# A change to a kernel

A Trainium2 kernel in raw Bass. Each change is traced through the code before it is run; then its result is given, and at the end why.

## The inputs

From the reference program:

~~~python
kernel_name = 'mk_hybrid_d1_jaxref_r8_30f164'
~~~

The reference program's inputs, by name, type and shape:

~~~text
L0_attn_a_x: float32 [8, 256, 128]
L0_attn_a_Qw: float32 [128, 128]
L0_attn_a_Kw: float32 [128, 128]
L0_attn_a_Vw: float32 [128, 128]
L0_attn_b_W_DQ: float32 [64, 8]
L0_attn_b_W_UQ: float32 [8, 64]
L0_attn_b_W_DKV: float32 [128, 8]
L0_attn_b_W_UKV: float32 [16, 128]
L0_attn_b_W_QR: float32 [64, 8]
L0_attn_b_W_KR: float32 [64, 8]
L0_attn_b_W_O: float32 [8, 8]
L0_attn_b_q_norm_w: float32 [8]
L0_attn_b_k_norm_w: float32 [8]
L0_ffn_ln1_g: float32 [128]
L0_ffn_ln1_b: float32 [128]
L0_ffn_ln2_g: float32 [128]
L0_ffn_ln2_b: float32 [128]
L0_ffn_wq: float32 [128, 128]
L0_ffn_bq: float32 [128]
L0_ffn_wk: float32 [128, 128]
L0_ffn_bk: float32 [128]
L0_ffn_wv: float32 [128, 128]
L0_ffn_bv: float32 [128]
L0_ffn_wo: float32 [128, 128]
L0_ffn_bo: float32 [128]
L0_ffn_gate_w: float32 [128, 8]
L0_ffn_gate_b: float32 [8]
L0_ffn_w1: float32 [8, 128, 512]
L0_ffn_b1: float32 [8, 512]
L0_ffn_w2: float32 [8, 512, 128]
L0_ffn_b2: float32 [8, 128]
~~~

## The kernel

This version passes the check below. Parts that the changes do not touch are left out, as marked.

~~~python
from contextlib import ExitStack
import concourse.bass as bass
from concourse import mybir
F32 = mybir.dt.float32
BF16 = mybir.dt.bfloat16
I32 = mybir.dt.int32
ALU = mybir.AluOpType
ACT = mybir.ActivationFunctionType
AX_X = mybir.AxisListType.X
P = 128
B, S = 8, 256
T = B * S
NT = T // P
CH = 512
NC = T // CH
H, DH = 16, 8
E, F = 8, 512
FC = F // P
NR = NT + E - 1
ROWS = 9 * DH
AUG = ROWS + 2
ROW = P + 1
SLOTS = 3
SLOT = H * S
LN_EPS = 1e-5
RMS_EPS = 1.1920929e-07
NEG = -1e30
HEAD_SCALE = DH ** -0.5
PB = P * S
QPARTS = 5
def at_least(eng, sem, count):
    if isinstance(count, int) and count <= 0:
        return
    eng.wait_ge(sem, count)
def hybrid_block_kernel(nc, a, out):
    ctx = ExitStack()
    with ctx:
        ctx.enter_context(nc.allow_non_contiguous_dma("small weights are laid out on load"))
        def sb(name, shape, dt=F32):
            return ctx.enter_context(nc.sbuf_tensor(name, shape, dt))
        def sems(prefix, names):
            each = {n: ctx.enter_context(nc.semaphore(prefix + "_" + n)) for n in names.split()}
            return each
        q_parts = nc.dram_tensor("q_parts", (B, QPARTS, P * S), BF16, kind="Internal")
        k_parts = nc.dram_tensor("k_parts", (B, 3, P * S), BF16, kind="Internal")
        routed_x = [nc.dram_tensor(f"routed_x{i}", (NR * P, ROW), F32, kind="Internal") for i in range(2)]
        moe_out = nc.dram_tensor("moe_out", (T + NR * P, P), F32, kind="Internal")
        X = sb("X", [P, T])
        HAT = sb("HAT", [P, NT * ROW])
        U = sb("U", [P, T])
        V = sb("V", [P, T])
        XT = sb("XT", [P, T])
        QP = sb("QP", [P, 3 * T], BF16)
        KP = sb("KP", [P, 3 * T], BF16)
        QS = sb("QS", [P, SLOTS * SLOT], BF16)
        KS = sb("KS", [P, SLOTS * SLOT], BF16)
        VP = sb("VP", [P, 2 * H * 32])
        PR = sb("PR", [P, 8 * CH])
        OT = sb("OT", [P, S])
        RC = sb("RC", [P, S])
        RES = sb("RES", [P, 2 * CH])
        MN = sb("MN", [P, 2 * 2 * 8])
        MHI = sb("MHI", [8, 2 * S], BF16)
        MLO = sb("MLO", [8, 2 * S], BF16)
# ... lines 65 to 69 left out
        WN = RES[:, 0:2 * P]
        WQ, WK, WV, WO = (sb(n, [P, P]) for n in ("WQ", "WK", "WV", "WO"))
        GW = sb("GW", [P, E])
        GBR = sb("GBR", [P, E])
        BVR = sb("BVR", [P, P])
        BOR = sb("BOR", [P, P])
        COLS = sb("COLS", [P, 8])
        BQ, BK, G1, BE1, G2, BE2, QNW, KNW = (COLS[:, i:i + 1] for i in range(8))
        EPS = sb("EPS", [P, 2])
        TABLE = sb("TABLE", [P, 1])
        BDQK = sb("BDQK", [P, 2 * P])
        BDQ, BDK = BDQK[:, 0:P], BDQK[:, P:2 * P]
        BDG, BDV, BDO = (sb(n, [P, P]) for n in ("BDG", "BDV", "BDO"))
        SMALL = sb("SMALL", [P, 64])
        IDF = sb("IDF", [P, P])
        IDB = sb("IDB", [P, P], BF16)
        MSK = sb("MSK", [P, 2 * P], BF16)
        MSKT = sb("MSKT", [P, P], BF16)
        TRI = sb("TRI", [P, P], BF16)
        ONB = sb("ONB", [P, P], BF16)
        SELN = [sb(f"SELN{g}", [P, P]) for g in range(2)]
        SELD = [sb(f"SELD{g}", [P, P]) for g in range(2)]
        BLK = sb("BLK", [P, P])
        BLKP = sb("BLKP", [P, P])
        REV = sb("REV", [P, E])
        J128 = sb("J128", [P, NT])
        I24 = sb("I24", [P, NR])
        ST = sb("ST", [P, NT * 6])
        tok = {n: sb("t_" + n, [P, NT]) for n in ("a", "b", "mean", "var", "std", "rstd", "c", "rt", "nm", "rs")}
        R = {n: RES[:, i * P:(i + 1) * P] for i, n in enumerate(("lg", "eq", "hot", "cnt", "s0", "s1", "slot"))}
        HOTB = sb("HOTB", [P, NT * E], BF16)
        RT_ = {n: sb("r_" + n, [P, E]) for n in ("n", "m0", "m1", "base")}
        TOP = sb("TOP", [P, NT])
        SLF = sb("SLF", [P, NT])
        SLOTI = sb("SLOTI", [P, NT], I32)
        CMP = RC[:, 0:NR * E]
        EXF = sb("EXF", [P, NR])
        EXI = sb("EXI", [P, NR], I32)
        IDS = sb("IDS", [P, NR], I32)
        bank = [ctx.enter_context(nc.psum_tensor(f"bank{i}", [P, CH], F32)) for i in range(8)]
        QT = QS[:, 0:2 * T].bitcast(F32)
        KT = QS[:, 2 * T:4 * T].bitcast(F32)
        PA = PR[:, 0:2 * S]
        PT = PR[:, 2 * S:4 * S]
        SQ, TOK = ([PR[:, o + i * CH:o + (i + 1) * CH] for i in range(2)] for o in (0, 2 * CH))
        MS, SD, INV = ([PR[:, 4 * CH + o + i * 64:4 * CH + o + (i + 1) * 64] for i in range(2)] for o in (0, P, 2 * P))
        KW, KK = PR[:, 5 * CH:6 * CH], PR[:, 6 * CH:7 * CH]
        TWS = V
        XS = [PR[:, i * ROW:(i + 1) * ROW] for i in range(4)]
        XST, YS, W1S, MIDT = ([PR[:, 4 * ROW + o + i * w:4 * ROW + o + (i + 1) * w] for i in range(n)]
                              for o, w, n in ((0, P, 2), (2 * P, P, 4), (6 * P, F, 2), (14 * P, F, 2)))
        FILL = QP[:, 0:2 * NR * ROW].bitcast(F32)
        GATH = XT
        RAW = [RES[:, g * S:(g + 1) * S] for g in range(2)]
# ... lines 124 to 139 left out
        FFN, ATTN_B = "ffn", "attention b"
        LAYERS = (FFN, ATTN_B, FFN)
        EARLY = 12
        s_out = ctx.enter_context(nc.semaphore("s_out"))
        counts = {"dve": 0, "act": 0}
        def dve_then(dve, ins):
            counts["dve"] += 1
            ins.then_inc(step["dve"], 1)
            dve.wait_ge(step["dve"], counts["dve"])
        def phase_end(eng, own, k):
            eng.drain().then_inc(own, 1)
            for other in (ph["pe"], ph["act"], ph["dve"], ph["pool"], ph["sp"]):
                if other is not own:
                    eng.wait_ge(other, k)
        def clear(eng, phase):
            for sem in phase.values():
                eng.sem_clear(sem)
        def tile_(buf, t, n=1):
            return buf[:, t * P:(t + n) * P]
        def hat_(t):
            return HAT[:, t * ROW:t * ROW + P]
        def stats(dve, src, t):
            return dve.bn_stats(ST[:, 6 * t:6 * t + 6], tile_(src, t))
        def part(buf, c, i):
            return buf[:, 6 * c * S:6 * (c + 1) * S].rearrange("p (b i s) -> p b i s", i=3, s=S)[:, :, i, :]
        def halves(x):
            return x.rearrange("p (b s) -> p b s", s=S)
        def ln_dve(dve, s, src, twice, first=0):
            for t in range(first, NT):
                last = stats(dve, src, t)
            if first < NT:
                dve_then(dve, last)
            st = ST[:, :].rearrange("p (t k) -> p t k", k=6)
            me, ve, mo, vo = (st[:, :, i] for i in (1, 2, 4, 5))
            ta, tb, mean, var = (tok[n][:, :] for n in ("a", "b", "mean", "var"))
            dve.tensor_tensor(ta, me, mo, ALU.subtract)
            dve.tensor_tensor(tb, ve, vo, ALU.add)
            dve_then(dve, dve.tensor_tensor(mean, me, mo, ALU.add))
            dve.tensor_scalar(mean, mean, 0.5, None, ALU.mult)
            dve_then(dve, dve.tensor_tensor(ta, ta, ta, ALU.mult))
            dve_then(dve, dve.scalar_tensor_tensor(out=var, in0=ta, scalar=float(P // 4), in1=tb,
                                                   op0=ALU.mult, op1=ALU.add))
            dve.tensor_scalar(var, var, 1.0 / P, None, ALU.mult).then_inc(s["var"], 1)
            dve.wait_ge(s["std"], 1)
            rstd = tok["rstd"][:, :]
            dve_then(dve, dve.reciprocal(rstd, tok["std"][:, :]))
            scale = rstd
            if twice:
                dve_then(dve, dve.tensor_tensor(ta, var, rstd, ALU.mult))
                dve.tensor_tensor(ta, ta, rstd, ALU.mult).then_inc(s["var2"], 1)
                dve.wait_ge(s["std2"], 1)
                dve_then(dve, dve.reciprocal(tb, tok["c"][:, :]))
                scale = tok["rt"][:, :]
                dve_then(dve, dve.tensor_tensor(scale, tb, rstd, ALU.mult))
            for t in range(NT):
                dve.tensor_scalar(hat_(t), tile_(src, t), mean[:, t:t + 1], scale[:, t:t + 1],
                                  ALU.subtract, ALU.mult).then_inc(s["hat"], 1)
        def ln_act(act, s, twice):
            act.activation(TABLE[:, :], EPS[:, 0:1], ACT.Sqrt)
            act.wait_ge(s["var"], 1)
            act.activation(tok["std"][:, :], tok["var"][:, :], ACT.Sqrt, bias=EPS[:, 0:1]).then_inc(s["std"], 1)
            if twice:
                act.wait_ge(s["var2"], 1)
                act.activation(tok["c"][:, :], tok["a"][:, :], ACT.Sqrt, bias=EPS[:, 0:1]).then_inc(s["std2"], 1)
        def transpose_pe(pe, s):
            for c in range(NC):
                pe.wait_ge(s["hat"], 4 * c + 4)
                for i in range(4):
                    last = pe.transpose(bank[c][:, i * P:(i + 1) * P], hat_(4 * c + i), IDF[:, :])
                last.then_inc(s["xt_ps"], 1)
        def transpose_act(act, s, gain=None, bias=None):
            for c in range(NC):
                act.wait_ge(s["xt_ps"], c + 1)
                dst = XT[:, c * CH:(c + 1) * CH]
                if gain is None:
                    act.activation(dst, bank[c][:, :], ACT.Copy).then_inc(s["xt"], 1)
                else:
                    act.activation(dst, bank[c][:, :], ACT.Identity, scale=gain, bias=bias).then_inc(s["xt"], 1)
        def attn_a_pe(pe):
            s = pa
            transpose_pe(pe, s)
            for c in range(NC):
# ... lines 222 to 230 left out
                for i in range(4):
                    last = pe.matmul(bank[c][:, i * P:(i + 1) * P], tile_(XT, 4 * c + i), wa["Vw"][:, :],
                                     start=True, stop=True)
                last.then_inc(s["v_ps"], 1)
            pe.wait_ge(s["q_ev"], NC)
            pe.wait_ge(s["k_ev"], NC)
            pe.wait_ge(s["v_ev"], NC)
            for step_ in range(NT + 2):
                t = step_
# ... lines 240 to 262 left out
        def attn_a_act(act):
# ... lines 264 to 267 left out
            for c in range(NC):
                act.wait_ge(s["q_ps"], c + 1)
                act.activation(QT[:, c * CH:(c + 1) * CH], bank[4 + c % 2][:, :], ACT.Copy).then_inc(s["q_ev"], 1)
                act.wait_ge(s["v_ps"], c + 1)
                act.activation(V[:, c * CH:(c + 1) * CH], bank[c][:, :], ACT.Copy).then_inc(s["v_ev"], 1)
            act.activation(TABLE[:, :], EPS[:, 0:1], ACT.Exp)
            for t in range(NT + 1):
# ... lines 275 to 287 left out
        def attn_a_dve(dve):
# ... lines 289 to 294 left out
            for step_ in range(NT + 2):
                t = step_
                if t < NT:
# ... lines 298 to 301 left out
                    dve.tensor_scalar(tok["nm"][:, t:t + 1], tok["a"][:, t:t + 1], -(float(P) ** -0.5), None,
                                      ALU.mult).then_inc(s["maxed"], 1)
                t = step_ - 2
                if 0 <= t < NT:
                    dve_then(dve, dve.reciprocal(tok["b"][:, t:t + 1], tok["rs"][:, t:t + 1]))
                    dve.wait_ge(s["o_ps"], t + 1)
                    dve.scalar_tensor_tensor(out=tile_(X, t), in0=bank[4 + t % 2][:, 0:P], scalar=tok["b"][:, t:t + 1],
                                             in1=tile_(X, t), op0=ALU.mult, op1=ALU.add).then_inc(s["done"], 1)
                    if t:
                        dve.wait_ge(s["done"], t)
                        stats(dve, X, t - 1)
        def slot_of(b):
            return (b % SLOTS) * SLOT
        def core_pe(pe, s, causal, wout):
# ... lines 316 to 348 left out
            def maxima(b, u):
                pe.wait_ge(s["maxed"], 16 * b + 8 * u + 8)
                at_least(pe, s["m_lo"], 2 * b + u)
                for qt in range(2):
                    last = pe.transpose(bank[5][0:8, u * S + qt * P:u * S + (qt + 1) * P],
                                        MN[:, u * 16 + qt * 8:u * 16 + qt * 8 + 8], IDF[:, :])
                last.then_inc(s["m_t"], 1)
# ... lines 356 to 372 left out
            def select(b, k):
                g = k % 2
                if k == 0:
                    pe.wait_ge(s["raw0"], b + 1)
                    at_least(pe, s["added"], b)
                if k == 1:
                    pe.wait_ge(s["raw1"], b + 1)
                o = (1 - k // 2) * S
                last = pe.matmul(bank[6][:, o:o + S], (SELD, SELN)[k // 2][g][:, :], RAW[g],
                                 start=(g == 0), stop=(g == 1))
                if k == 3:
                    last.then_inc(s["selected"], 1)
            def project(b):
                pe.wait_ge(s["normed"], b + 1)
                for i in range(2):
                    last = pe.matmul(bank[6][:, i * P:(i + 1) * P], OT[:, i * P:(i + 1) * P], wout[:, :],
                                     start=True, stop=True)
                last.then_inc(s["projected"], 1)
            def batch(b, now, before, last_):
                for n in range(H):
# ... lines 393 to 409 left out
                    if n == 14 and last_:
                        project(b - 2)
            pe.wait_ge(s_pre["q_done"], 2 * NC)
            pe.wait_ge(s_pre["v_ev"], NC)
            batch(0, True, False, False)
            batch(1, True, True, False)
# ... lines 416 to 419 left out
        def core_act(act, s, causal):
            def exps(b, n):
                act.wait_ge(s["st"], 16 * b + n + 1)
                if n % 4 == 0:
                    at_least(act, s["pv"], 4 * b + n // 4 - 1)
                w = CH - P if causal else CH
                act.activation(PR[:, (n % 8) * CH:(n % 8) * CH + w], bank[2 + n % 2][:, 0:w], ACT.Exp,
                               scale=HEAD_SCALE).then_inc(s["exped"], 1)
            def high(b, u):
                act.wait_ge(s["m_t"], 2 * b + u + 1)
                at_least(act, s["shift1"] if u else s["shift0"], 32 * b)
                act.activation(MHI[:, u * S:(u + 1) * S], bank[5][0:8, u * S:(u + 1) * S], ACT.Copy)\
                    .then_inc(s["m_hi"], 1)
            def raw(b, g):
                act.wait_ge(s["pv"], 4 * b + 2 * g + 2)
                at_least(act, s["selected"], b)
                act.activation(RAW[g], bank[7 if g else 4][:, 0:S], ACT.Copy).then_inc(s["raw1" if g else "raw0"], 1)
            def batch(b, now, before, last_):
                for n in range(H):
                    if before:
                        exps(b - 1, n)
                    if n == 2 and before:
                        high(b - 1, 1)
                    if n == 4 and last_:
                        raw(b - 2, 1)
                    if n == 10 and now:
                        high(b, 0)
                    if n == 13 and before:
                        raw(b - 1, 0)
            act.activation(TABLE[:, :], EPS[:, 0:1], ACT.Exp)
# ... lines 450 to 455 left out
        def core_dve(dve, s, acc):
            def maximum(b, n):
                dve.wait_ge(s["scored"], 16 * b + n + 1)
                if n % 8 == 0:
                    at_least(dve, s["m_t"], 2 * b - 1 + n // 8)
                u = n // 8
                o = MN[:, u * 16:(u + 1) * 16].rearrange("p (t n) -> p t n", n=8)[:, :, n % 8]
                dve.tensor_reduce(out=o, in_=bank[n % 2][:, :].rearrange("p (t k) -> p t k", k=S), axis=AX_X,
                                  op=ALU.max, negate=True).then_inc(s["maxed"], 1)
            def low(b, u):
                dve.wait_ge(s["m_hi"], 2 * b + u + 1)
                at_least(dve, s["shift1"] if u else s["shift0"], 32 * b)
                dve.tensor_tensor(MLO[:, u * S:(u + 1) * S], bank[5][0:8, u * S:(u + 1) * S],
                                  MHI[:, u * S:(u + 1) * S], ALU.subtract).then_inc(s["m_lo"], 1)
            def invert(b, i):
                dve.wait_ge(s["selected"], b + 1)
                dve.reciprocal(RC[:, i * P:(i + 1) * P], bank[6][:, S + i * P:S + (i + 1) * P]).then_inc(s["inverted"], 1)
            def divide(b):
                dve.wait_ge(s["inverted"], 2 * b + 2)
                at_least(dve, s["projected"], b)
                dve.tensor_tensor(OT[:, :], bank[6][:, 0:S], RC[:, :], ALU.mult).then_inc(s["normed"], 1)
            def add(b):
                dve.wait_ge(s["projected"], b + 1)
                d = acc[:, bass.ds(b * S, S)]
                dve.tensor_tensor(d, d, bank[6][:, 0:S], ALU.add).then_inc(s["added"], 1)
            def batch(b, now, before, last_):
                for n in range(H):
                    if now:
                        maximum(b, n)
                    if n == 3 and before:
                        low(b - 1, 1)
                    if n == 4 and not now and before:
                        dve.wait_ge(s["added"], EARLY // 2)
                        for t in range(EARLY):
                            stats(dve, acc, t)
                    if n in (9, 10) and last_:
                        invert(b - 2, n - 9)
                    if n == 11 and now:
                        low(b, 0)
                    if n == 12 and last_:
                        divide(b - 2)
                    if n == 15 and last_:
                        add(b - 2)
            batch(0, True, False, False)
            batch(1, True, True, False)
# ... lines 501 to 506 left out
        def core_pool(pool, s, inner):
            def pad(b):
                src = V[:, bass.ds(b * S, S)].rearrange("p (k j r d) -> p k j r d", k=2, j=4, r=4)
                dst = VP[:, :].rearrange("p (k j r c) -> p k j r c", k=2, j=4, r=4)
                for r in range(4):
                    at_least(pool, s["pv"], 4 * b - 3 + r)
                    o = 16 * (r % 2)
                    pool.tensor_copy(dst[:, :, :, r, o:o + DH], src[:, :, :, r, :]).then_inc(s["v_padded"], 1)
            pool.wait_ge(s_pre["v_ev"], NC)
            pad(0)
            if inner:
# ... lines 518 to 520 left out
        def core_sp(sp, s, parts):
            def store_parts(c):
                sp.wait_ge(s_pre["q_done"], 2 * (c + 1))
                sp.dma_start(bass.AP(k_parts, 6 * c * PB, [[S, P], [PB, 6], [1, S]]),
                             KP[:, 6 * c * S:6 * (c + 1) * S].rearrange("p (x s) -> p x s", s=S)).then_inc(parts[c], 16)
                for b in (2 * c, 2 * c + 1):
                    for first, n in ((0, 3), (3, 2)):
                        sp.dma_start(bass.AP(q_parts, (QPARTS * b + first) * PB, [[S, P], [PB, n], [1, S]]),
                                     QP[:, 3 * b * S:(3 * b + n) * S].rearrange("p (i s) -> p i s", s=S))\
                            .then_inc(parts[c], 16)
            def load(b):
                sp.wait_ge(parts[b // 2], 80)
                at_least(sp, s["st"], 16 * (b - SLOTS + 1))
                sem, o = (s["qk_in0"], s["qk_in1"])[b % 2], slot_of(b)
                for i in range(3):
                    rows = slice(3 * DH * i, 3 * DH * (i + 1))
                    sp.dma_start(QS[rows, o:o + SLOT],
                                 bass.AP(q_parts, (QPARTS * b + i) * PB, [[SLOT, 3 * DH], [1, SLOT]])).then_inc(sem, 16)
                    sp.dma_start(KS[rows, o:o + SLOT],
                                 bass.AP(k_parts, 3 * b * PB, [[SLOT, 3 * DH], [1, SLOT]])).then_inc(sem, 16)
            def ready(b):
                sp.wait_ge((s["qk_in0"], s["qk_in1"])[b % 2], 96 * (b // 2 + 1))
                sp.sem_inc(s["qk_ready"], 1)
            def shift(b, u):
                sp.wait_ge(s["m_lo"], 2 * b + u + 1)
                o = slot_of(b) + u * 8 * S
                for row, m in ((ROWS, MHI), (ROWS + 1, MLO)):
                    sp.dma_start(QS[row:row + 1, o:o + 8 * S].rearrange("o (n t) -> o n t", t=S),
                                 m[:, u * S:(u + 1) * S]).then_inc(s["shift1"] if u else s["shift0"], 16)
            for c in range(NC):
                store_parts(c)
                if c == 1:
                    load(0)
                if c == 2:
                    load(1)
            ready(0)
            for b in range(B + 1):
                if 1 <= b < B - 1:
                    load(b + 1)
                if b >= 1:
                    shift(b - 1, 1)
                if b < B:
                    shift(b, 0)
                if b + 1 < B:
                    ready(b + 1)
        def second_parts(act, s, c):
            for i, buf in enumerate((QP, KP)):
                act.wait_ge(s["r2"], 2 * c + i + 1)
                act.activation(part(buf, c, 1), halves(RES[:, i * CH:(i + 1) * CH]), ACT.Copy).then_inc(s["ka"], 1)
        def third_parts(pool, s):
            for c in range(NC):
                for i, buf in enumerate((QP, KP)):
                    pool.wait_ge(s["ka"], 2 * c + i + 1)
                    pool.tensor_tensor(part(buf, c, 2), halves(RES[:, i * CH:(i + 1) * CH]), part(buf, c, 1),
                                       ALU.subtract).then_inc(s["q_done"], 1)
        def ffn_pre_pe(pe, s):
            transpose_pe(pe, s)
            for c in range(NC):
                pe.wait_ge(s["xt"], c + 1)
                xc = XT[:, c * CH:(c + 1) * CH]
                at_least(pe, s["r2"], 2 * (c - 1))
                pe.matmul(bank[4 + c % 2][:, :], WQ[:, :], xc, start=True, stop=True).then_inc(s["q_ps"], 1)
                pe.matmul(bank[6 + c % 2][:, :], WK[:, :], xc, start=True, stop=True).then_inc(s["k_ps"], 1)
                for i in range(4):
                    last = pe.matmul(bank[c][:, i * P:(i + 1) * P], tile_(XT, 4 * c + i), WV[:, :],
                                     start=True, stop=True)
                last.then_inc(s["v_ps"], 1)
        def ffn_pre_act(act, s):
            ln_act(act, s, True)
            transpose_act(act, s, G1, BE1)
            for c in range(NC):
                for i, (sem, bk, bias, buf) in enumerate(((s["q_ps"], 4, BQ, QP), (s["k_ps"], 6, BK, KP))):
                    act.wait_ge(sem, c + 1)
                    act.activation(part(buf, c, 0), halves(bank[bk + c % 2][:, :]), ACT.Identity, bias=bias)\
                        .then_inc(s["qa"], 1)
                second_parts(act, s, c)
        def ffn_pre_dve(dve, s, first):
            ln_dve(dve, s, X, True, first)
            for c in range(NC):
                for i, (bk, bias, buf) in enumerate(((4, BQ, QP), (6, BK, KP))):
                    dve.wait_ge(s["qa"], 2 * c + i + 1)
                    at_least(dve, s["q_done"], 2 * (c - 1) + i + 1)
                    dve.scalar_tensor_tensor(out=halves(RES[:, i * CH:(i + 1) * CH]), in0=halves(bank[bk + c % 2][:, :]),
                                             scalar=bias, in1=part(buf, c, 0), op0=ALU.add, op1=ALU.subtract)\
                        .then_inc(s["r2"], 1)
                dve.wait_ge(s["v_ps"], c + 1)
                dve.tensor_tensor(V[:, c * CH:(c + 1) * CH].rearrange("p (t n) -> p t n", n=P),
                                  bank[c][:, :].rearrange("p (t n) -> p t n", n=P),
                                  BVR[:, :].rearrange("p (o n) -> p o n", o=1).to_broadcast([P, 4, P]), ALU.add)\
                    .then_inc(s["v_ev"], 1)
        def inner_residual(pool, s):
            for t in range(NT):
                pool.wait_ge(s["hat"], t + 1)
                pool.tensor_scalar(tile_(U, t), hat_(t), tok["c"][:, t:t + 1], None, ALU.mult)\
                    .then_inc(s["u0"], 1)
            pool.wait_ge(s["u0"], NT)
            u = U[:, :].rearrange("p (t n) -> p t n", n=P)
            pool.tensor_tensor(u, u, BOR[:, :].rearrange("p (o n) -> p o n", o=1).to_broadcast([P, NT, P]), ALU.add)\
                .then_inc(s["u0"], 1)
        def expert_reg(eng, i):
            return eng.value_load(EXI[0:1, i:i + 1], min_val=0, max_val=E - 1)
        def ffn_post_pe(pe, s, first_layer):
            v = dict(hat=s["v_hat"], xt_ps=s["v_xt_ps"])
            transpose_pe(pe, v)
            for t in range(NT):
                if t % 4 == 0:
# ... lines 627 to 661 left out
        def ffn_post_act(act, s):
            ln_act(act, dict(var=s["v_var"], std=s["v_std"]), False)
            transpose_act(act, dict(xt_ps=s["v_xt_ps"], xt=s["v_xt"]), G2, BE2)
            for k in range(NR + 1):
                i = k
                if i < NR:
                    act.wait_ge(s["x_t"], i + 1)
                    at_least(act, s["up"], i - 1)
                    act.activation(XST[i % 2], bank[i % 2][:, 0:P], ACT.Identity, scale=G2, bias=BE2).then_inc(s["x_tb"], 1)
                i = k - 1
                if i >= 0:
                    act.wait_ge(s["mid"], i + 1)
                    act.activation(MIDT[i % 2], MIDT[i % 2], ACT.Relu).then_inc(s["relu"], 1)
        def ffn_post_dve(dve, s, rows, first_layer, last_layer):
            ln_dve(dve, dict(var=s["v_var"], std=s["v_std"], hat=s["v_hat"]), U, False, EARLY)
            dve.wait_ge(s["logits"], 1)
            def te(buf):
                return buf.rearrange("p (t e) -> p t e", e=E)
            def over_t(row):
                return row.rearrange("p (o e) -> p o e", o=1).to_broadcast([P, NT, E])
            def over_e(col):
                return col.rearrange("p (t o) -> p t o", o=1).to_broadcast([P, NT, E])
            lg, eq, hot, cnt, s0, s1, sl = (te(R[n]) for n in ("lg", "eq", "hot", "cnt", "s0", "s1", "slot"))
            dve_then(dve, dve.tensor_tensor(lg, te(bank[4][:, 0:P]), over_t(GBR[:, :]), ALU.add))
            dve_then(dve, dve.tensor_reduce(out=TOP[:, :], in_=lg, axis=AX_X, op=ALU.max))
            dve_then(dve, dve.tensor_tensor(eq, lg, over_e(TOP[:, :]), ALU.is_equal))
            dve_then(dve, dve.tensor_tensor(eq, eq, over_t(REV[:, :]), ALU.mult))
            dve_then(dve, dve.tensor_reduce(out=TOP[:, :], in_=eq, axis=AX_X, op=ALU.max))
            dve_then(dve, dve.tensor_tensor(hot, over_e(TOP[:, :]), over_t(REV[:, :]), ALU.is_equal))
# ... lines 691 to 694 left out
            for d in (1, 2, 4, 8):
                dve.tensor_copy(dst[:, 0:d, :], src[:, 0:d, :])
                dve_then(dve, dve.tensor_tensor(dst[:, d:, :], src[:, d:, :], src[:, 0:NT - d, :], ALU.add))
                src, dst, other = dst, other, dst
            total = src[:, NT - 1, :]
            cmp_n = CMP[:, 0:E * NT].rearrange("p (e j) -> p e j", j=NT)
            dve_then(dve, dve.tensor_tensor(cmp_n, total.rearrange("p (e o) -> p e o", o=1).to_broadcast([P, E, NT]),
                                            J128[:, :].rearrange("p (o j) -> p o j", o=1).to_broadcast([P, E, NT]),
                                            ALU.is_gt))
            dve_then(dve, dve.tensor_reduce(out=RT_["n"][:, :], in_=cmp_n, axis=AX_X, op=ALU.add))
            a_, b_ = RT_["n"], RT_["m0"]
            for d in (1, 2, 4):
                dve.tensor_copy(b_[:, 0:d], a_[:, 0:d])
                dve_then(dve, dve.tensor_tensor(b_[:, d:E], a_[:, d:E], a_[:, 0:E - d], ALU.add))
                a_, b_ = b_, (RT_["m1"] if b_ is RT_["m0"] else RT_["m0"])
            ends = a_
            dve_then(dve, dve.tensor_tensor(RT_["base"][:, :], ends[:, :], RT_["n"][:, :], ALU.subtract))
            dve_then(dve, dve.tensor_scalar(RT_["base"][:, :], RT_["base"][:, :], float(P), None, ALU.mult))
            dve_then(dve, dve.tensor_tensor(sl, src, cnt, ALU.subtract))
            dve_then(dve, dve.tensor_tensor(sl, te(bank[5][:, 0:P]), sl, ALU.add))
            dve_then(dve, dve.tensor_tensor(sl, sl, over_t(RT_["base"][:, :]), ALU.add))
            dve_then(dve, dve.tensor_tensor(sl, sl, hot, ALU.mult))
            dve_then(dve, dve.tensor_reduce(out=SLF[:, :], in_=sl, axis=AX_X, op=ALU.add))
            dve.tensor_copy(SLOTI[:, :], SLF[:, :]).then_inc(s["slots"], 1)
            cmp_i = CMP[:, :].rearrange("p (i e) -> p i e", e=E)
# ... lines 720 to 729 left out
            def first_weights(i):
                at_least(dve, s["up"], i - 1)
                dve.tensor_copy(W1S[i % 2], W1[:, bass.ds(expert[i] * F, F)]).then_inc(s["w1"], 1)
            first_weights(0)
            first_weights(1)
            for k in range(1, NR + 2):
                i = k - 1
                if i < NR:
# ... lines 738 to 740 left out
                    dve.tensor_tensor(MIDT[i % 2].rearrange("p (c t) -> p c t", t=P),
                                      bank[2 + i % 2][:, :].rearrange("p (c t) -> p c t", t=P),
                                      bias.to_broadcast([P, FC, P]), ALU.add).then_inc(s["mid"], 1)
                    dve.tensor_copy(IDS[:, i:i + 1], XS[i % 4][:, P:ROW].bitcast(I32)).then_inc(s["ids"], 1)
                i = k + 1
# ... lines 746 to 749 left out
                if 0 <= i < NR:
                    dve.wait_ge(s["down"], i + 1)
                    at_least(dve, rows[f"out{i % 4}"], 16 * (i // 4))
                    dve.tensor_tensor(YS[i % 4], bank[6 + i % 2][:, 0:P], B2R[:, bass.ds(expert[i] * P, P)], ALU.add)\
                        .then_inc(s["y"], 1)
            for c in range(NC):
                c4 = slice(c * CH, (c + 1) * CH)
                dve.tensor_tensor(X[:, c4], X[:, c4], U[:, c4], ALU.add).then_inc(s["xu"], 1)
            dve.wait_ge(s["xu"], NC)
            for c in range(NC):
                c4 = slice(c * CH, (c + 1) * CH)
                dve.wait_ge(s[f"back{c}"], 16)
                dve.tensor_tensor(X[:, c4], X[:, c4], GATH[:, c4], ALU.add).then_inc(s["done"], 1)
                if not last_layer:
                    dve.wait_ge(s["done"], c + 1)
                    for t in range(4 * c, 4 * c + 4):
                        stats(dve, X, t)
        def rows_of(t):
            return bass.IndirectOffsetOnAxis(SLOTI[:, t:t + 1], 0)
        def ffn_post_pool(pool, s, rows, rx):
            pool.wait_ge(s["slots"], 1)
            for t in range(NT):
                pool.indirect_dma_start(bass.AP(rx, 0, [[ROW, NR * P], [1, ROW]]), rows_of(t),
                                        HAT[:, t * ROW:(t + 1) * ROW], None).then_inc(rows["scattered"], 16)
            for i in range(NR):
                pool.wait_ge(s["ids"], i + 1)
                pool.wait_ge(s["y"], i + 1)
                pool.indirect_dma_start(bass.AP(moe_out, 0, [[P, T + NR * P], [1, P]]),
                                        bass.IndirectOffsetOnAxis(IDS[:, i:i + 1], 0), YS[i % 4], None)\
                    .then_inc(rows[f"out{i % 4}"], 16)
        def ffn_post_sp(sp, s, rows, rx, last_layer):
# ... lines 781 to 786 left out
            for i in range(4):
                sp.wait_ge(rows[f"out{i}"], 16 * ((NR - 1 - i) // 4 + 1))
            for c in range(NC):
                sp.dma_start(GATH[:, c * CH:(c + 1) * CH].rearrange("p (t c) -> p t c", c=P),
                             bass.AP(moe_out, c * CH * P, [[P, P], [P * P, CH // P], [1, P]])).then_inc(s[f"back{c}"], 16)
            if last_layer:
                for c in range(NC):
                    sp.wait_ge(s["done"], c + 1)
                    sp.dma_start(bass.AP(out.tensor, c * CH * P, [[P, P], [P * P, CH // P], [1, P]]),
                                 X[:, c * CH:(c + 1) * CH].rearrange("p (t c) -> p t c", c=P)).then_inc(s_out, 16)
                sp.wait_ge(s_out, 16 * NC)
        def b_small_pe(pe):
            pe.wait_ge(prep["repeated"], 1)
            pe.matmul(bank[7][:, 0:P], TWS[0:64, 0:P], TWS[0:64, P:2 * P], start=True, stop=True)
            pe.matmul(bank[7][:, P:2 * P], TWS[:, 2 * P:3 * P], TWS[:, 3 * P:4 * P], start=True, stop=True)
            pe.matmul(bank[7][:, 2 * P:3 * P], TWS[0:64, 4 * P:5 * P], TWS[0:64, 5 * P:6 * P], start=True, stop=True)
            pe.matmul(bank[7][:, 3 * P:4 * P], TWS[:, 2 * P:3 * P], TWS[:, 6 * P:7 * P], start=True, stop=True)\
                .then_inc(prep["product"], 1)
        GROUPS = NT // 2
        QKB, VB = (7, 0, 3), (1, 2)
        def b_pre_pe(pe, s):
            transpose_pe(pe, s)
            for step_ in range(GROUPS + 2):
                g = step_
                c = g // 2
                if g < GROUPS:
                    pe.wait_ge(s["xt"], 2 if c == 0 else NC)
                    at_least(pe, s["scaled"], g - 2)
                    for i in range(2):
                        last = pe.matmul(bank[QKB[g % 3]][:, i * S:(i + 1) * S], tile_(XT, 2 * g + i), BDQK[:, :],
                                         start=True, stop=True)
                    last.then_inc(s["qk_ps"], 1)
                    if g % 2 == 0:
                        at_least(pe, s["v_ev"], c - 1)
                    for i in range(2):
                        o = (2 * (g % 2) + i) * P
                        last = pe.matmul(bank[VB[c % 2]][:, o:o + P], tile_(XT, 2 * g + i), BDV[:, :],
                                         start=True, stop=True)
                    if g % 2:
                        last.then_inc(s["v_ps"], 1)
                g = step_ - 2
                c = g // 2
                if g >= 0:
                    pe.wait_ge(s["scaled"], g + 1)
                    if g % 2 == 0:
                        at_least(pe, s["r2"], 2 * c - 1)
                        at_least(pe, s["kw"], c)
                    for i in range(2):
                        for x in range(2):
                            o = (2 * (g % 2) + i) * P
                            last = pe.transpose(bank[4 + x][:, o:o + P], TOK[g % 2][:, (2 * i + x) * P:(2 * i + x + 1) * P],
                                                IDF[:, :])
                    last.then_inc(s["turned"], 1)
                    if g % 2 == 0:
                        at_least(pe, s["kk"], c)
                        pe.matmul(bank[6][:, :], BDG[:, :], XT[:, c * CH:(c + 1) * CH], start=True, stop=True)\
                            .then_inc(s["g_ps"], 1)
        def b_pre_act(act, s):
            ln_act(act, s, False)
            transpose_act(act, s)
            for step_ in range(GROUPS + 3):
                g = step_
                if g < GROUPS:
                    act.wait_ge(s["qk_ps"], g + 1)
                    at_least(act, s["ms"], g - 1)
                    act.activation(SQ[g % 2], bank[QKB[g % 3]][:, :], ACT.Square).then_inc(s["sq"], 1)
                g = step_ - 1
                if 0 <= g < GROUPS:
                    act.wait_ge(s["ms"], g + 1)
                    act.activation(SD[g % 2], MS[g % 2], ACT.Sqrt, bias=EPS[:, 1:2], scale=1.0 / DH)\
                        .then_inc(s["sd"], 1)
                if step_ % 2 or step_ < 4:
                    continue
                c = (step_ - 4) // 2
                act.wait_ge(s["turned"], 2 * c + 2)
                at_least(act, s["kk"], c)
                act.activation(KW, bank[5][:, :], ACT.Identity, scale=KNW).then_inc(s["kw"], 1)
                act.activation(part(QP, c, 0), halves(bank[4][:, :]), ACT.Identity, scale=QNW).then_inc(s["qa"], 1)
                act.wait_ge(s["v_ps"], c + 1)
                act.activation(V[:, c * CH:(c + 1) * CH], bank[VB[c % 2]][:, :], ACT.Copy).then_inc(s["v_ev"], 1)
                act.wait_ge(s["kk"], c + 1)
                act.activation(part(KP, c, 0), halves(KK), ACT.Copy).then_inc(s["qa"], 1)
                second_parts(act, s, c)
        def b_small_dve(dve):
            def tiled(dst, src, by_head, n):
                rep = src.rearrange("p (o d) -> p o d", o=1) if by_head else src.rearrange("p (d o) -> p d o", o=1)
                shape = [n, H, DH] if by_head else [n, DH, H]
                view = dst.rearrange("p (a b) -> p a b", b=shape[2])
                return dve.tensor_copy(view, rep.to_broadcast(shape))
            tiled(TWS[0:64, 0:P], SMALL[0:64, 0:8], True, 64)
            tiled(TWS[0:64, P:2 * P], SMALL[0:64, 8:16], False, 64)
            tiled(TWS[:, 2 * P:3 * P], SMALL[:, 16:24], True, P)
            tiled(TWS[:, 3 * P:4 * P], SMALL[:, 24:32], False, P)
            tiled(TWS[0:64, 4 * P:5 * P], SMALL[0:64, 40:48], True, 64)
            tiled(TWS[0:64, 5 * P:6 * P], SMALL[0:64, 48:56], False, 64)
            tiled(TWS[:, 6 * P:7 * P], SMALL[:, 32:40], True, P).then_inc(prep["repeated"], 1)
            dve.tensor_tensor(BDO[:, :].rearrange("p (h o) -> p h o", o=DH),
                              BLK[:, :].rearrange("p (h o) -> p h o", o=DH),
                              SMALL[:, 56:64].rearrange("p (x o) -> p x o", x=1).to_broadcast([P, H, DH]), ALU.mult)
            dve.wait_ge(prep["product"], 1)
            for i, (dst, blk) in enumerate(((BDQ, BLKP), (BDK, BLKP), (BDG, BLKP), (BDV, BLK))):
                last = dve.tensor_tensor(dst[:, :], bank[7][:, i * P:(i + 1) * P], blk[:, :], ALU.mult)
            last.then_inc(prep["blocks"], 1)
        def b_pre_dve(dve, s, first):
            ln_dve(dve, s, X, False, first)
            def by_head(x):
                return x.rearrange("p (y n) -> p y n", n=H)
            for step_ in range(GROUPS + 3):
                g = step_
                if g < GROUPS:
                    dve.wait_ge(s["sq"], g + 1)
                    at_least(dve, s["sd"], g - 1)
                    dve.tensor_reduce(out=by_head(MS[g % 2]), in_=SQ[g % 2].rearrange("p (y d n) -> p y n d", d=DH, n=H),
                                      axis=AX_X, op=ALU.add).then_inc(s["ms"], 1)
                g = step_ - 1
                if 0 <= g < GROUPS:
                    dve.wait_ge(s["sd"], g + 1)
                    dve_then(dve, dve.reciprocal(INV[g % 2], SD[g % 2]))
                    at_least(dve, s["turned"], g - 1)
                    inv = INV[g % 2].rearrange("p (y o n) -> p y o n", o=1, n=H).to_broadcast([P, 4, DH, H])
                    dve.tensor_tensor(TOK[g % 2].rearrange("p (y d n) -> p y d n", d=DH, n=H),
                                      bank[QKB[g % 3]][:, :].rearrange("p (y d n) -> p y d n", d=DH, n=H), inv, ALU.mult)\
                        .then_inc(s["scaled"], 1)
                if step_ % 2 or step_ < 4:
                    continue
                c = (step_ - 4) // 2
                dve.wait_ge(s["turned"], 2 * c + 2)
                dve.wait_ge(s["g_ps"], c + 1)
                at_least(dve, s["qa"], 2 * c)
                at_least(dve, s["r2"], 2 * c)
                dve.wait_ge(s["kw"], c + 1)
                dve.tensor_tensor(KK, bank[6][:, :], KW, ALU.add).then_inc(s["kk"], 1)
                dve.wait_ge(s["qa"], 2 * c + 1)
                at_least(dve, s["q_done"], 2 * c - 1)
                dve.scalar_tensor_tensor(out=halves(RES[:, 0:CH]), in0=halves(bank[4][:, :]), scalar=QNW,
                                         in1=part(QP, c, 0), op0=ALU.mult, op1=ALU.subtract).then_inc(s["r2"], 1)
                dve.wait_ge(s["kk"], c + 1)
                dve.wait_ge(s["qa"], 2 * c + 2)
                at_least(dve, s["q_done"], 2 * c)
                dve.tensor_tensor(halves(RES[:, CH:2 * CH]), halves(KK), part(KP, c, 0), ALU.subtract)\
                    .then_inc(s["r2"], 1)
        def parts_of(p):
            return (p["parts0"], p["parts1"], p["parts2"], p["parts3"])
        block = ctx.enter_context(nc.Block())
        @block.sync
        def _(sp):
            sp.dma_start(X[:, :].rearrange("p (t c) -> p t c", c=P),
                         bass.AP(a["x"].tensor, 0, [[P, P], [P * P, NT], [1, P]])).then_inc(ld["x"], 16)
            for n in ("Qw", "Kw", "Vw"):
                sp.dma_start(wa[n][:, :], a[n]).then_inc(ld["wa"], 16)
            def column(dst, name, dims, first=0):
                sp.dma_start(dst, bass.AP(a[name].tensor, first, dims)).then_inc(ld["small"], 16)
            def repeated(dst, name, n, sem):
                sp.dma_start(dst, bass.AP(a[name].tensor, 0, [[0, P], [1, n]])).then_inc(sem, 16)
            for dst, name in ((WN[:, 0:P], "wq"), (WN[:, P:2 * P], "wk"), (WV[:, :], "wv"), (WO[:, :], "wo")):
                sp.dma_start(dst, a[name]).then_inc(ld["ffn"], 16)
            sp.dma_start(GW[:, :], a["gate_w"]).then_inc(ld["ffn"], 16)
            repeated(GBR[:, :], "gate_b", E, ld["ffn"])
            repeated(BVR[:, :], "bv", P, ld["ffn"])
            repeated(BOR[:, :], "bo", P, ld["ffn"])
            for dst, name in ((G1, "ln1_g"), (BE1, "ln1_b"), (G2, "ln2_g"), (BE2, "ln2_b")):
                column(dst, name, [[1, P], [1, 1]])
            for dst, name in ((BQ, "bq"), (BK, "bk")):
                for d in range(DH):
                    column(dst[H * d:H * (d + 1), :], name, [[DH, 4], [4 * DH, 4]], d)
            for dst, name in ((QNW, "q_norm_w"), (KNW, "k_norm_w")):
                column(dst, name, [[1, DH], [0, H]])
            column(SMALL[0:64, 0:8], "W_DQ", [[8, 64], [1, 8]])
            column(SMALL[0:64, 8:16], "W_UQ", [[1, 64], [64, 8]])
            column(SMALL[:, 16:24], "W_DKV", [[8, P], [1, 8]])
            column(SMALL[:, 24:40], "W_UKV", [[1, P], [P, 16]])
# ... lines 958 to 978 left out
            phase_end(sp, ph["sp"], k)
            for n, layer in enumerate(LAYERS):
                if n:
                    clear(sp, s_post)
# ... lines 983 to 995 left out
        def _(pool):
            built = 0
            def done(ins, k=1):
                nonlocal built
                ins.then_inc(cst["pool"], 1)
                built += 1
                if k:
                    pool.wait_ge(cst["pool"], built)
            def where(buf, pattern, cm, base, op, fill):
                done(pool.affine_select(out=buf, in_=buf, compare_op=op, fill=fill, base=base, pattern=pattern,
                                        channel_multiplier=cm))
            for buf, v in ((IDF, 0.0), (IDB, 0.0), (MSK, NEG), (MSKT, 0.0), (TRI, 1.0), (BLK, 1.0), (BLKP, 1.0),
                           (SELN[0], 0.0), (SELN[1], 0.0), (SELD[0], 0.0), (SELD[1], 0.0)):
                done(pool.memset(buf[:, :], v))
            done(pool.memset(MSK[:, 0:P], 0.0))
            for buf in (IDF, IDB):
                where(buf[:, :], [[-1, P]], 1, 0, ALU.not_equal, 1.0)
            where(MSK[:, 0:P], [[-1, P]], 1, 0, ALU.is_ge, NEG)
            where(MSKT[:, :], [[1, P]], -1, 0, ALU.is_ge, NEG)
# ... lines 1015 to 1036 left out
            pool.wait_ge(ld["ffn"], 128)
            for i, dst in enumerate((WQ, WK)):
                src = WN[:, i * P:(i + 1) * P].rearrange("p (j r d) -> p j r d", j=4, r=4)
                view = dst[:, :].rearrange("p (d r j) -> p d r j", r=4, j=4)
# ... lines 1041 to 1043 left out
            phase_end(pool, ph["pool"], k)
            for n, layer in enumerate(LAYERS):
                third_parts(pool, s_pre)
                core_pool(pool, s_core, layer is FFN)
# ... lines 1048 to 1113 left out
_A, _B, _FF = "L0_attn_a_", "L0_attn_b_", "L0_ffn_"
_NAMES = {n: _A + n for n in ("x", "Qw", "Kw", "Vw")}
# ... lines 1116 to 1118 left out
def kernel(**inputs):
# ... lines 1120 to 1124 left out
    for short, name in _NAMES.items():
        arr = np.ascontiguousarray(inputs[name])
        arrays[f"in_{short}"] = arr
        args[short] = nc.dram_tensor(f"in_{short}", arr.shape, mybir.dt.from_np(arr.dtype), kind="ExternalInput").ap()
    out = nc.dram_tensor("out_x", (B, S, P), F32, kind="ExternalOutput").ap()
# ... lines 1130 to 1133 left out
~~~

## The check

Each version is built for the chip and then run in the instruction-level simulator with its race detector on. The run must end, and the outputs must be finite and agree with the reference within bounds. A version can fail by a data race, a semaphore race, a deadlock, NaN or inf, wrong values, a read of memory that it has not written, or a refusal by the build. The simulator fills memory that was never written with NaN and refuses most reads of bytes that still belong to an earlier tile.

## Change 1, to the kernel above

~~~diff
--- before.py
+++ after.py
@@ -563,10 +563,9 @@
                     shift(b, 0)
                 if b + 1 < B:
                     ready(b + 1)
-        def second_parts(act, s, c):
-            for i, buf in enumerate((QP, KP)):
-                act.wait_ge(s["r2"], 2 * c + i + 1)
-                act.activation(part(buf, c, 1), halves(RES[:, i * CH:(i + 1) * CH]), ACT.Copy).then_inc(s["ka"], 1)
+        def second_part(act, s, c, i):
+            act.wait_ge(s["r2"], 2 * c + i + 1)
+            act.activation(part((QP, KP)[i], c, 1), halves(RES[:, i * CH:(i + 1) * CH]), ACT.Copy).then_inc(s["ka"], 1)
         def third_parts(pool, s):
             for c in range(NC):
                 for i, buf in enumerate((QP, KP)):
@@ -593,7 +592,8 @@
                     act.wait_ge(sem, c + 1)
                     act.activation(part(buf, c, 0), halves(bank[bk + c % 2][:, :]), ACT.Identity, bias=bias)\
                         .then_inc(s["qa"], 1)
-                second_parts(act, s, c)
+                for i in range(2):
+                    second_part(act, s, c, i)
         def ffn_pre_dve(dve, s, first):
             ln_dve(dve, s, X, True, first)
             for c in range(NC):
@@ -844,7 +844,7 @@
         def b_pre_act(act, s):
             ln_act(act, s, False)
             transpose_act(act, s)
-            for step_ in range(GROUPS + 3):
+            for step_ in range(GROUPS + 5):
                 g = step_
                 if g < GROUPS:
                     act.wait_ge(s["qk_ps"], g + 1)
@@ -855,18 +855,24 @@
                     act.wait_ge(s["ms"], g + 1)
                     act.activation(SD[g % 2], MS[g % 2], ACT.Sqrt, bias=EPS[:, 1:2], scale=1.0 / DH)\
                         .then_inc(s["sd"], 1)
-                if step_ % 2 or step_ < 4:
-                    continue
+                c = (step_ - 2) // 2
+                if step_ % 2 == 0 and 0 <= c < NC:
+                    act.wait_ge(s["v_ps"], c + 1)
+                    act.activation(V[:, c * CH:(c + 1) * CH], bank[VB[c % 2]][:, :], ACT.Copy).then_inc(s["v_ev"], 1)
+                c = (step_ - 6) // 2
+                if step_ % 2 == 0 and 0 <= c < NC:
+                    second_part(act, s, c, 1)
                 c = (step_ - 4) // 2
-                act.wait_ge(s["turned"], 2 * c + 2)
-                at_least(act, s["kk"], c)
-                act.activation(KW, bank[5][:, :], ACT.Identity, scale=KNW).then_inc(s["kw"], 1)
-                act.activation(part(QP, c, 0), halves(bank[4][:, :]), ACT.Identity, scale=QNW).then_inc(s["qa"], 1)
-                act.wait_ge(s["v_ps"], c + 1)
-                act.activation(V[:, c * CH:(c + 1) * CH], bank[VB[c % 2]][:, :], ACT.Copy).then_inc(s["v_ev"], 1)
-                act.wait_ge(s["kk"], c + 1)
-                act.activation(part(KP, c, 0), halves(KK), ACT.Copy).then_inc(s["qa"], 1)
-                second_parts(act, s, c)
+                if step_ % 2 == 0 and 0 <= c < NC:
+                    act.wait_ge(s["turned"], 2 * c + 2)
+                    at_least(act, s["kk"], c)
+                    act.activation(KW, bank[5][:, :], ACT.Identity, scale=KNW).then_inc(s["kw"], 1)
+                    act.activation(part(QP, c, 0), halves(bank[4][:, :]), ACT.Identity, scale=QNW).then_inc(s["qa"], 1)
+                c = (step_ - 5) // 2
+                if step_ % 2 and 0 <= c < NC:
+                    act.wait_ge(s["kk"], c + 1)
+                    act.activation(part(KP, c, 0), halves(KK), ACT.Copy).then_inc(s["qa"], 1)
+                    second_part(act, s, c, 0)
         def b_small_dve(dve):
             def tiled(dst, src, by_head, n):
                 rep = src.rearrange("p (o d) -> p o d", o=1) if by_head else src.rearrange("p (d o) -> p d o", o=1)
@@ -891,7 +897,7 @@
             ln_dve(dve, s, X, False, first)
             def by_head(x):
                 return x.rearrange("p (y n) -> p y n", n=H)
-            for step_ in range(GROUPS + 3):
+            for step_ in range(GROUPS + 4):
                 g = step_
                 if g < GROUPS:
                     dve.wait_ge(s["sq"], g + 1)
@@ -907,24 +913,23 @@
                     dve.tensor_tensor(TOK[g % 2].rearrange("p (y d n) -> p y d n", d=DH, n=H),
                                       bank[QKB[g % 3]][:, :].rearrange("p (y d n) -> p y d n", d=DH, n=H), inv, ALU.mult)\
                         .then_inc(s["scaled"], 1)
-                if step_ % 2 or step_ < 4:
-                    continue
                 c = (step_ - 4) // 2
-                dve.wait_ge(s["turned"], 2 * c + 2)
-                dve.wait_ge(s["g_ps"], c + 1)
-                at_least(dve, s["qa"], 2 * c)
-                at_least(dve, s["r2"], 2 * c)
-                dve.wait_ge(s["kw"], c + 1)
-                dve.tensor_tensor(KK, bank[6][:, :], KW, ALU.add).then_inc(s["kk"], 1)
-                dve.wait_ge(s["qa"], 2 * c + 1)
-                at_least(dve, s["q_done"], 2 * c - 1)
-                dve.scalar_tensor_tensor(out=halves(RES[:, 0:CH]), in0=halves(bank[4][:, :]), scalar=QNW,
-                                         in1=part(QP, c, 0), op0=ALU.mult, op1=ALU.subtract).then_inc(s["r2"], 1)
-                dve.wait_ge(s["kk"], c + 1)
-                dve.wait_ge(s["qa"], 2 * c + 2)
-                at_least(dve, s["q_done"], 2 * c)
-                dve.tensor_tensor(halves(RES[:, CH:2 * CH]), halves(KK), part(KP, c, 0), ALU.subtract)\
-                    .then_inc(s["r2"], 1)
+                if step_ % 2 == 0 and 0 <= c < NC:
+                    dve.wait_ge(s["g_ps"], c + 1)
+                    at_least(dve, s["qa"], 2 * c)
+                    at_least(dve, s["r2"], 2 * c)
+                    dve.wait_ge(s["kw"], c + 1)
+                    dve.tensor_tensor(KK, bank[6][:, :], KW, ALU.add).then_inc(s["kk"], 1)
+                    dve.wait_ge(s["qa"], 2 * c + 1)
+                    at_least(dve, s["q_done"], 2 * c - 1)
+                    dve.scalar_tensor_tensor(out=halves(RES[:, 0:CH]), in0=halves(bank[4][:, :]), scalar=QNW,
+                                             in1=part(QP, c, 0), op0=ALU.mult, op1=ALU.subtract).then_inc(s["r2"], 1)
+                c = (step_ - 5) // 2
+                if step_ % 2 and 0 <= c < NC:
+                    dve.wait_ge(s["qa"], 2 * c + 2)
+                    at_least(dve, s["q_done"], 2 * c)
+                    dve.tensor_tensor(halves(RES[:, CH:2 * CH]), halves(KK), part(KP, c, 0), ALU.subtract)\
+                        .then_inc(s["r2"], 1)
         def parts_of(p):
             return (p["parts0"], p["parts1"], p["parts2"], p["parts3"])
         block = ctx.enter_context(nc.Block())
~~~

### Trace

1. Hunks, in order.
 - `second_parts` becomes `second_part(act, s, c, i)`: the same wait on `r2`, the same RES half, `part(QP or KP, c, 1)` and `ka`.
 - `ffn_pre_act` calls it for i = 0, 1.
 - `b_pre_act`: the loop grows from 11 to 13 steps. V evacuation moves to step 2c+2, KW and QP part 0 are at 2c+4, KP part 0 and `second_part(c,0)` at 2c+5, and `second_part(c,1)` at 2c+6.
 - `b_pre_dve`: the loop goes from 11 to 12 steps. The KK add and RES[0] stay at 2c+4, and RES[1] moves to 2c+5. The waits `turned >= 2c+2` and the second `kk >= c+1` are gone.

2. FFN helper. With c=0 the calls wait `r2` 1 then 2, and `ka` becomes 1 then 2. With c=3 they wait 7 then 8. The loop is the old body unrolled over i, and its buffers (QP, KP)[i] match. The printed code has no other caller of `second_parts`. Equivalent.

3. Trip coverage with NC=4, GROUPS=8. ACT V runs at steps 2, 4, 6, 8; KW/QP at 4, 6, 8, 10; KP and i=0 at 5, 7, 9, 11; i=1 at 6, 8, 10, 12. `range(13)` contains step 12. DVE uses 4, 6, 8, 10 and 5, 7, 9, 11, and `range(12)` contains 11. Early steps give negative c (step 2 gives (2-6)//2 = -2), which the guards reject. Totals: `v_ev` 4, `qa` 8, `ka` 8, `r2` 8, `kk` 4, `kw` 4. These are the counts that core's `v_ev >= NC` and `q_done >= 2*NC` rest on.

4. Counter meanings. ACT raises `qa` to 2c+1 at step 2c+4 and to 2c+2 at 2c+5. It raises `ka` to 2c+1 at 2c+5 and to 2c+2 at 2c+6; the next (c+1,0) comes at 2c+7. DVE raises `r2` to 2c+1 then 2c+2. Could i=1 of chunk c and i=0 of chunk c+1 swap? Steps 2c+6 and 2c+7 keep them apart, so the pool wait `ka >= 2c+i+1` still names the right half. Each semaphore has one incrementing engine, and the Trainium skill's PSUM page calls the ScalarE and VectorE queues strict FIFO.

5. Does DVE still see the transposes without `turned`? DVE reads bank 4 after `kw >= c+1` and `qa >= 2c+1`. ACT raised both after `act.wait_ge(s["turned"], 2 * c + 2)`. Bank 6 is covered by `g_ps >= c+1`. The removed wait is carried transitively.

6. Does DVE still see its own KK without `kk >= c+1`? This matters, since the Trainium skill's VectorE page says that the DRAIN does not make a same-engine read-after-write safe. At step 2c+5 DVE waits `qa >= 2c+2`. ACT issues that increment on the KK copy, after `act.wait_ge(s["kk"], c + 1)`. The KK write had therefore completed. For c=0: kk=1, then ACT qa=2, then the DVE read.

7. Overwrites in SBUF.
 - KK for chunk c+1 waits `qa >= 2c+2` (ACT's read) and `r2 >= 2c+2` (DVE's own read, now at 2c+5). Both readers are covered.
 - KW for chunk c waits `kk >= c`, which is the previous add.
 - RES[0] for chunk c waits `q_done >= 2c-1`: pool's (c-1,0) read, itself after `ka` 2c-1 and so after ACT's read.
 - RES[1] waits `q_done >= 2c`: pool's (c-1,1), which in turn waited `ka` 2c. Chunk 3 waits 5 and 6, the matching values.

8. PSUM banks. V for chunk c reads VB[c%2]. ACT waits `v_ps >= c+1`, raised after the fourth matmul of the chunk at PE step 2c+1. PE refills that bank for chunk c+2 only after `v_ev >= c+1`. Bank 4 is refilled after `r2 >= 2c-1`, which follows DVE's read of chunk c-1 and, through `qa`, ACT's. Bank 5 refills after `kw >= c`, bank 6 after `kk >= c`. Can ACT and DVE meet on one bank now? ACT's Square uses QKB[g%3] while DVE's scaling uses the previous group's bank, and DVE reaches group g's bank only after `sd >= g+1`, which follows the Square. DVE's bank 4 read follows `qa` 2c+1, ACT's last bank 4 read of that chunk; ACT's next one waits `turned` 2c+4, behind PE's `r2 >= 2c+1`. No meeting.

9. Deadlock, middle trip c=1, ACT step 6. It first needs `qk_ps` 7, from the first part of PE step 6.
 - That lies behind PE step 4 (group 2 transposes: `r2 >= 1`, `kw >= 1`, `kk >= 1`) and PE step 5 (`scaled` 4).
 - DVE step 4 gives scaled 4, kk 1 and r2 1, needing ACT step 4 (kw 1, qa 1). ACT step 4 needs `turned` 2 from PE step 3. Met.
 - ACT step 6 then waits `ms` 6, the head of DVE step 5, evacuates V chunk 2 on `v_ps` 3 from PE step 5, and waits `r2 >= 2` for `second_part(0,1)`.
 - DVE step 5 supplies r2=2, needing `sd` 5, `turned` 3 (PE step 4), and `qa` 2, from ACT step 5. ACT step 5 needs kk 1 and r2 1 only. Met.
 - ACT step 6 next needs `turned` 4: PE step 5, behind scaled 4. Met.
 - DVE step 6 needs `sq` 7, `sd` 6, `turned` 4, kw 2, qa 3 and `q_done >= 1`. The last follows ka 1 at ACT step 5. Met.

10. First trip: ACT step 2 waits `v_ps` 1 from PE step 1, which needs only `xt`. PE step 4 wants `v_ev >= 1`, given by ACT step 2. Last trip: DVE step 11 waits qa 8 (ACT step 11) and `q_done >= 6`, which needs ka 6 from ACT step 10. That ACT step's i=1 of chunk 2 waits r2 6 from DVE step 9. ACT step 12 waits r2 8 from DVE step 11. No cycle.

11. V alias: `TWS = V`. Could the earlier V write strike a reader of TWS? `b_small_pe` reads it to make `product`, and `prep["blocks"]` follows. The printed `transpose_pe`/`xt` path precedes every V write, and the write moved only within b_pre; the placement of `b_small_*` is in left-out lines, so nothing is guessed there. Moving V before KW adds no shared buffer.

12. Exit to core. SP stores after `q_done >= 2(c+1)`. QP part 0 is behind qa, r2 and ka; KP part 0 is behind qa 2c+2, r2 2c+2 and ka 2c+2; both part 1 writes are behind ka. Core exponentials overwrite KK's PR range only after PE saw `q_done` 8, hence ka 8, hence r2 8, DVE's final KK read. Ordered.

13. Weighing. The riskiest new access is DVE's KK read at step 2c+5 without its own `kk` wait, closed by `dve.wait_ge(s["qa"], 2 * c + 2)` behind ACT's `kk` wait. The interleaved queues have a consistent order in the first, middle and last trips, and the arithmetic and operands are unchanged. The forecast is that the version passes; the remaining doubt lies in the left-out lines.

Verdict before the run: it passes the check (chance of passing: 93 in 100).

### Result

The version passed the check.

## Why change 1 passed

A near version deadlocked:

~~~text
DeadlockException: Deadlock detected!
simulate(): machine quiescent with 25 timeline(s) still parked — deadlock:
  core 0 I-1329: parked on SemWait { wait: SyncWait { sync_type: semaphore, id: 158, ant_name: Some("p_ka"), wait_mode: sem_ge_imm, wait_value: Some(1), wait_reg: None }, receive_overhead_ns: 35 }
  core 0 I-2234: parked on SemWait { wait: SyncWait { sync_type: semaphore, id: 148, ant_name: Some("p_qk_ps"), wait_mode: sem_ge_imm, wait_value: Some(6), wait_reg: None }, receive_overhead_ns: 4 }
[cut]
~~~

From that version to this one:

~~~diff
--- before.py
+++ after.py
@@ -856,4 +856,8 @@
                     act.activation(SD[g % 2], MS[g % 2], ACT.Sqrt, bias=EPS[:, 1:2], scale=1.0 / DH)\
                         .then_inc(s["sd"], 1)
+                c = (step_ - 2) // 2
+                if step_ % 2 == 0 and 0 <= c < NC:
+                    act.wait_ge(s["v_ps"], c + 1)
+                    act.activation(V[:, c * CH:(c + 1) * CH], bank[VB[c % 2]][:, :], ACT.Copy).then_inc(s["v_ev"], 1)
                 c = (step_ - 6) // 2
                 if step_ % 2 == 0 and 0 <= c < NC:
@@ -870,6 +874,4 @@
                     act.activation(part(KP, c, 0), halves(KK), ACT.Copy).then_inc(s["qa"], 1)
                     second_part(act, s, c, 0)
-                    act.wait_ge(s["v_ps"], c + 1)
-                    act.activation(V[:, c * CH:(c + 1) * CH], bank[VB[c % 2]][:, :], ACT.Copy).then_inc(s["v_ev"], 1)
         def b_small_dve(dve):
             def tiled(dst, src, by_head, n):
~~~

The easiest place to break is the V evacuation in `b_pre_act`. At PE step 4 (g=4, c=2), PE raises `qk_ps` to 5. It then stops at `at_least(pe, s["v_ev"], c - 1)`, needing `v_ev` 1 because chunk 2 reuses chunk 0's bank, `VB[0]`.

In the near version ACT copied V chunk 0 only at step 5. That copy stood behind the head of the same step, `act.wait_ge(s["qk_ps"], g + 1)` with value 6. PE raises 6 only in step 5, after passing its `v_ev` wait, so the two wait on each other. The message fits: `p_qk_ps` is parked at 6. `p_ka` is parked at 1 because `second_part(act, s, 0, 0)` also stands in ACT step 5. The PE `v_ev` wait is likely in the cut part.

This version places the copy under `c = (step_ - 2) // 2`. `v_ev` 1 then comes at ACT step 2, needing `qk_ps` 3 and `v_ps` 1. `v_ev` 2 comes at ACT step 4, needing `qk_ps` 5, which PE raises before its `v_ev` 1 wait. PE step 6 needs `v_ev` 2.

The rule comes from the code's in-order waits: a release must not stand behind a wait that its receiver can satisfy only after that release. The split K subtraction stays ordered by `dve.wait_ge(s["qa"], 2 * c + 2)`, which follows ACT's own `kk` wait.

The trace in hindsight. The forecast was right. Step 10 decided it: "PE step 4 wants `v_ev >= 1`, given by ACT step 2". It did not follow the later refill: PE step 6 wants `v_ev` 2, given by ACT step 4.

Step 1 miscounts: "the second `kk >= c+1`". The old DVE block has only one such wait.

Step 9 is wrong that "ACT step 5 needs kk 1 and r2 1 only": the head of that step also waits for `qk_ps` 6 and `ms` 5, and `qk_ps` 6 is the wait on which the near version parked. Here PE can raise it, since `v_ev` 1 came at ACT step 2. The rest of step 9 and steps 3, 6, 7 and 8 recount correctly. Step 11 left the placement of `b_small_*` open, and step 12's claim about the core exponentials rests on left-out lines that raise `st`. The passing run settles both for the simulator only; no chip run is shown.

To carry over. When copies that free PSUM banks move to later steps of interleaved engine loops, compare each release's step with the first refill that waits on it, counting the waits at the head of the releasing step.
